# A change to a kernel

A Trainium2 kernel in raw Bass. Each change is traced through the code before it is run; then its result is given, and at the end why.

## The inputs

From the reference program:

~~~python
kernel_name = 'mk_perceiver_d2_seqx_r8_18cf1c'
~~~

The reference program's inputs, by name, type and shape:

~~~text
x: float32 [1, 64, 256]
ctx_512: float32 [1, 6272, 64]
L0_xattn_Wq: float32 [256, 256]
L0_xattn_Wkv_expand: float32 [512, 64]
L0_xattn_Wout: float32 [256, 256]
L0_attn_gamma: float32 [256]
L0_attn_beta: float32 [256]
L0_attn_W_in: float32 [1024, 256]
L0_attn_W_out: float32 [256, 512]
L0_attn_dt: float32 [512]
L0_ffn_Wg: float32 [8, 256, 256]
L0_ffn_Wu: float32 [8, 256, 256]
L0_ffn_Wd: float32 [8, 256, 256]
L0_ffn_Ga: float32 [2, 256, 64]
L0_ffn_Gb: float32 [2, 64, 256]
L0_ffn_Ua: float32 [2, 256, 64]
L0_ffn_Ub: float32 [2, 64, 256]
L0_ffn_Da: float32 [2, 256, 64]
L0_ffn_Db: float32 [2, 64, 256]
L0_ffn_Wr: float32 [256, 8]
L0_ffn_temperature: float32 [1]
L1_xattn_Wq: float32 [2048, 256]
L1_xattn_w_kc_q: float32 [16, 128, 192]
L1_xattn_w_kc_kv: float32 [16, 128, 64]
L1_xattn_W_qr: float32 [16, 192, 64]
L1_xattn_W_kr: float32 [16, 64, 64]
L1_xattn_Wo: float32 [256, 2048]
L1_attn_W_attn: float32 [256, 768]
L1_attn_b_attn: float32 [768]
L1_attn_W_proj: float32 [256, 256]
L1_attn_b_proj: float32 [256]
L1_ffn_router_w: float32 [32, 256]
L1_ffn_w_gate: float32 [32, 256, 96]
L1_ffn_w_up: float32 [32, 256, 96]
L1_ffn_w_down: float32 [32, 96, 256]
~~~

## The kernel

This version passes the check below. Parts that the changes do not touch are left out, as marked.

~~~python
from contextlib import ExitStack
import math
import numpy as np
import concourse.bass as bass
from concourse import mybir
F32 = mybir.dt.float32
F32R = mybir.dt.float32r
BF16 = mybir.dt.bfloat16
ALU = mybir.AluOpType
ACT = mybir.ActivationFunctionType
AX = mybir.AxisListType.X
P = 128
S = 64
D = 256
DC = D // P
EPS = 1e-5
FMAX = float(np.finfo(np.float32).max)
HUGE = 1e30
A_HD, A_NH = 16, 16
B_INNER = 512
C_E, C_F, C_R, C_LORA = 8, 256, 64, 2
GOLDEN_CENTER = 1.0 / math.e
GOLDEN_LOWER = 0.5 - math.log(4.0 / 3.0)
GOLDEN_UPPER = 0.5
CTX, L = 6272, 64
NT = CTX // P
X_H, X_K, X_CQ, X_R = 16, 128, 192, 64
X_HALF = X_CQ // 2
E_HD, E_NH = 8, 32
F_E, F_K, F_I = 32, 8, 96
GRP = 2
GH = X_H // GRP
GQ = GH * S
QT = GQ // P
BODY = 7
NPASS = NT // BODY
KGROUPS = -(-NT // 4)
KEYS_FIRST = 4
KEYS_HALF = 8
KEYS_LAST = 11
CHUNK = BODY * P
HALF = CHUNK // 2
HALVES = ((0, 4), (4, BODY))
F_STEPS = F_E // 4
BANK = 512
C_ID, C_ADDA, C_CAPA, C_ADDE, C_CAPE, C_PAR, C_BLKA, C_BLKE, C_ROPE, C_ONE, C_NH = (
    0, 128, 192, 256, 320, 384, 386, 394, 410, 666, 667)
C_N = 672
def constants():
# ... lines 50 to 64 left out
    sin, cos = rope(S, X_CQ)
    for n, t in enumerate((cos[:, :X_HALF], cos[:, X_HALF:], sin[:, :X_HALF], sin[:, X_HALF:])):
        c[:X_HALF, C_ROPE + n * S:C_ROPE + (n + 1) * S] = t.T
    c[:, C_ONE] = 1.0
    c[:, C_NH] = -0.5
    return c
def rope(length, dim, each=2):
    inv = (1.0 / np.float32(10000.0) ** (np.arange(0, dim, 2, dtype=np.float32) / np.float32(dim)))
    f = np.arange(length, dtype=np.float32)[:, None] * inv.astype(np.float32)[None, :]
    return (np.repeat(np.sin(f), each, axis=-1).astype(np.float32),
            np.repeat(np.cos(f), each, axis=-1).astype(np.float32))
SLOT = (0, 1, 2, 0, 1, 2, 1)
SLOT_AGE = (4, 2, 4, 3, 3, 3, 2)
SPLIT = (0, 1, 2, 3, 0, 1, 2)
SPLIT_AGE = (3, 3, 3, 7, 4, 4, 4)
C_PAIR = (1, 2, 3, 0)
QK_BANK = (5, 3, 4, 5)
QHK_BANK = (6, 7)
QBIG_BANK = ((2, 3), (3, 0))
Q_BANK = (2, 3)
FOLDS_FIRST = 5
FOLD_BANK = (1, 2)
MAX_BANK = (6, 7, 4, 5)
LOW_POOL = (3, 4)
LAG = 2
MAX_AFTER = (1, 1, 1, 1, 1, 1, 2)
NORMS = ("a", "b", "b2", "c", "d", "e", "f")
def low_parts(g, i, j):
    if g == 0 and j in LOW_POOL:
        return "probs_low_pool", i * len(LOW_POOL) + (LOW_POOL.index(j) + 1)
    each = BODY - len(LOW_POOL)
    if g == 0:
        return "probs_low", i * each + (1 + sum(k not in LOW_POOL for k in range(j)))
    return "probs_low", i * BODY + (each * NPASS + j + 1)
W = dict(start=11, xT=4, d_xT=8, a_softmax=3, a_probs=3, a_o=2, a_oT=2, b_norm=10, b_gate=4, c_norm=13,
         max=7, next_max=5, q_rope=4, d_norm=10, max_row=1, den=4, e_norm=13, e_softmax=14, e_probs=1, e_o=2, e_oT=2, f_norm=11)
LOADS = dict(x=1, cst=1, actx=2, awkv=1, awq=1, awo=1, b=3, bw=2, cgu_first=1, lora=3, cgu=1, cdown=1, ctx=1,
             rope=1, wr=2, wo=2, wq=1, kcq=1, fwr=1, ebias=2, ew=2, fgu=1, fdown=1)
def build(nc, dram, out):
    with ExitStack() as ctx:
        base = -(-nc.sbuf_base // 64) * 64
        width = (nc.sbuf_usable_end - base) // 4 - 16
        ctx.enter_context(nc.sbuf_tensor("arena", [P, width], F32))
        def at(name, col, shape, dtype=F32):
            assert col + math.prod(shape[1:]) <= width, name
            return nc.alloc_sbuf_tensor_at(name, shape, dtype, offset=base + 4 * col)
        R1 = 0
        R2 = 12288
        R3 = 20480
# ... lines 114 to 117 left out
        R8 = 42368
        R9 = 45952
        R10 = 49024
        VEC = R10 + C_N + 3 * D + 2 * P
        WORK = VEC + 512
        l0_gu = at("l0_gu", R1, [P, DC, C_E, 2 * C_F])
        l0_down = at("l0_down", R1 + 8192, [P, DC, C_E, D])
        qhk = at("qhk", R1, [P, X_H, S])
        q_lo = at("q_lo", R1 + 1024, [X_HALF, X_H, S])
        q_hi = at("q_hi", R1 + 2048, [X_HALF, X_H, S])
        q_lo_sin = at("q_lo_sin", R1 + 3072, [X_HALF, X_H, S])
        q_hi_sin = at("q_hi_sin", R1 + 4096, [X_HALF, X_H, S])
        l1_gu = at("l1_gu", R1, [P, DC, F_E // 2, 4 * F_I])
        x_wq = at("x_wq", R2, [P, DC, X_H * X_K])
        x_kcq = at("x_kcq", R2 + 4096, [P, X_H, X_CQ])
        x_kckv = at("x_kckv", R2 + 7168, [P, X_H, L])
        l1_down = at("l1_down", R2, [F_I, F_E, D])
        x_wo = at("x_wo", R3, [P, X_H, D])
        att_a = dict(kbd=at("kbd_a", R4, [P, DC, 8, S]), sc=at("sc_a", R4 + 1024, [P, 8, S]),
                     pt=at("pt_a", R4 + 1536, [P, 4, P]))
        x_qk = at("x_qk", R4, [X_HALF, 2, X_H, L])
        e_w = at("e_w", R4, [P, DC, 3 * D])
        e_wp = at("e_wp", R4 + 1536, [P, DC, D])
        turned = at("turned", R5, [P, NT, L])
        a_wq = at("a_wq", R5 + 3136, [P, DC, D])
# ... lines 143 to 157 left out
        q_hh = at("q_hh", R7 + 3328, [P, X_H * S], F32R)
        q_lm = at("q_lm", R7 + 4352, [P, X_H * S], F32R)
# ... lines 160 to 197 left out
        rope_q = cst[0:X_HALF, C_ROPE:C_ROPE + 4 * S].rearrange("p (n s) -> p n s", n=4)
        used = [0]
        def cols(w, rows=P):
            used[0] += w
            assert used[0] <= 512
            return vec[0:rows, used[0] - w:used[0]]
# ... lines 204 to 218 left out
        ps = ctx.enter_context(nc.psum_tensor("ps", [P, 8 * BANK], F32))
        def bank(b, n=BANK, start=0, rows=slice(0, P)):
            return ps[rows, b * BANK + start:b * BANK + start + n]
        sems = {}
        def ev(name):
            if name not in sems:
                sems[name] = ctx.enter_context(nc.semaphore(name))
            return sems[name]
        def loaded(eng, name):
            eng.wait_ge(ev("ld_" + name), 16 * LOADS[name])
        steps = {"dve": 0}
        def mark(ins):
            steps["dve"] += 1
            ins.then_inc(ev("dve_step"), 1)
            return steps["dve"]
        def link(eng, ins):
            eng.wait_ge(ev("dve_step"), mark(ins))
# ... lines 236 to 242 left out
        def _(sp):
            def load(name, dst, src):
                sp.dma_start(dst, src).then_inc(ev("ld_" + name), 16)
            load("x", res[:, :], dram["x"])
            load("cst", cst[:, :], dram["cst"])
# ... lines 248 to 274 left out
            load("ebias", e_bp[:, :], dram["e_bp"].partition_broadcast(S))
            sp.wait_ge(ev("q_low"), GRP)
            sp.wait_ge(ev("wo_fold_psum"), X_H // 2)
            load("ew", e_w[:, :, :], dram["e_w"])
            load("ew", e_wp[:, :, :], dram["e_wp"])
# ... lines 280 to 285 left out
        def _(pool):
            def norm_scale(t):
                pool.wait_ge(ev("variance"), 1 + NORMS.index(t))
                pool.tensor_tensor(rstd, var_eps, cst[0:S, C_NH:C_NH + 1], ALU.pow).then_inc(ev("rstd"), 1)
            loaded(pool, "cst")
            norm_scale("a")
# ... lines 292 to 298 left out
            pool.tensor_tensor(kv[:, :, :].rearrange("p t (f e) -> p t f e", e=2), pairs,
                               cos.unsqueeze(3).broadcast_to([P, NT, half, 2]), ALU.mult).then_inc(ev("rope_cos"), 1)
            for a, b in ((0, half), (half, 0)):
                pool.tensor_tensor(
# ... lines 303 to 306 left out
                if a == 0:
                    norm_scale("c")
            pool.wait_ge(ev("rope_cos"), 1)
            pool.wait_ge(ev("rope_sin"), 2)
            pool.tensor_tensor(kv[:, :, 0:half], kv[:, :, 0:half], turned[:, :, 0:half],
                               ALU.subtract).then_inc(ev("roped"), 1)
            pool.tensor_tensor(kv[:, :, half:L], kv[:, :, half:L], turned[:, :, half:L],
                               ALU.add).then_inc(ev("roped"), 1)
            norm_scale("d")
            def stage_kv(g, i, half):
                a, b = HALVES[half]
                n = i * 2 + (g * 2 * NPASS + half)
                src = kv[:, bass.ds(i * BODY + a, b - a), :] if not isinstance(i, int) else \
                    kv[:, i * BODY + a:i * BODY + b, :]
                free = i * BODY + (g * NT - (BODY - b))
                if not isinstance(free, int) or free > 0:
                    pool.wait_ge(ev("weighted"), free)
                pool.tensor_copy(st_kv[:, a:b, :], src).then_inc(ev("kv_staging"), 1)
                pool.tensor_copy(st_kvh[:, a:b, 0:L], src).then_inc(ev("kv_staging"), 1)
                pool.wait_ge(ev("kv_staging"), 2 * n + 2)
                pool.tensor_tensor(st_kvl[:, a:b, 0:L], st_kv[:, a:b, :], st_kvh[:, a:b, 0:L].bitcast(F32),
                                   ALU.subtract).then_inc(ev("kv_staged"), 1)
            pool.wait_ge(ev("b_done"), 1)
            pool.memset(st_kvh[:, :, L:L + 1].bitcast(F32), 1.0).then_inc(ev("kv_ones"), 1)
            pool.memset(st_kvl[:, :, L:L + 1].bitcast(F32), 0.0).then_inc(ev("kv_ones"), 1)
            def pool_low(i, j):
                pool.wait_ge(ev("probs"), i * BODY + (j + 1))
                pool.tensor_tensor(probs_l[:, SPLIT[j], :], probs[:, SLOT[j], :], probs_h[:, SPLIT[j], :].bitcast(F32),
                                   ALU.subtract).then_inc(ev("probs_low_pool"), 1)
            stage_kv(0, 0, 0)
            stage_kv(0, 0, 1)
            for j in LOW_POOL:
                pool_low(0, j)
            with pool.Fori(1, NPASS) as i:
                stage_kv(0, i, 0)
                stage_kv(0, i, 1)
                for j in LOW_POOL:
                    pool_low(i, j)
            for half in range(2):
                stage_kv(1, 0, half)
            with pool.Fori(1, NPASS) as i:
                for half in range(2):
                    stage_kv(1, i, half)
            norm_scale("e")
            norm_scale("f")
        @block.scalar
        def _(act):
            def softmax_exp(t):
                sc, nh = att[t]["sc"], att[t]["nh"]
                for u in range(2):
                    hs = slice(u * nh // 2, (u + 1) * nh // 2)
                    act.wait_ge(ev(t + "_shifted"), u + 1)
                    act.activation(sc[:, hs, :], sc[:, hs, :], ACT.Exp).then_inc(ev(t + "_exp"), 1)
            def probs_turned(t):
                pairs = att[t]["nh"] // 2
                for u in range(2):
                    act.wait_ge(ev(t + "_probsT_psum"), u + 1)
                    act.activation(att[t]["pt"][:, u * pairs // 2:(u + 1) * pairs // 2, :],
                                   bank(6 + u, pairs // 2 * P).rearrange("p (j q) -> p j q", j=pairs // 2),
                                   ACT.Copy).then_inc(ev(t + "_probsT"), 1)
            act.wait_ge(ev("dt_min"), 1)
            act.activation(dt_e, dt_col, ACT.Exp, bias=dt_min, scale=-1.0).then_inc(ev("dt_exp"), 1)
# ... lines 369 to 373 left out
            for n in range(4):
# ... lines 375 to 378 left out
                act.activation(x_qk[:, n // 2, 8 * (n % 2):8 * (n % 2) + 8, :],
                               bank(QK_BANK[n], rows=slice(0, X_HALF)).rearrange("p (h d) -> p h d", h=8),
                               ACT.Copy).then_inc(ev("qk_fold"), 1)
            act.wait_ge(ev("c_logits"), 1)
            act.wait_ge(ev("temp_inv"), 1)
# ... lines 384 to 390 left out
            for j in range(C_E // 2):
                if j == C_E // 2 - 1:
                    act.wait_ge(ev("lora_x_psum"), 1)
                    act.activation(lora_x[:, :, :], bank(6, 2 * S).rearrange("p (q s) -> p q s", q=2),
                                   ACT.Copy).then_inc(ev("lora_x"), 1)
                act.wait_ge(ev("c_gu"), j + 1)
                act.activation(c_mid[:, j, :], bank(2 + j, C_F), ACT.Silu).then_inc(ev("c_silu"), 1)
            def keys_high(n):
                w = min(4, NT - 4 * n) * P
                act.wait_ge(ev("keysT"), n + 1)
                act.activation(keys[0:L, n * BANK:n * BANK + w], bank(n % 2, w, rows=slice(0, L)),
                               ACT.Copy).then_inc(ev("keys_high"), 1)
            for n in range(2):
                act.wait_ge(ev("c_midT_psum"), n + 1)
                act.activation(c_midT[:, 2 * n:2 * n + 2, :, :],
                               bank(2 + n).rearrange("p (j f q) -> p j f q", j=2, f=2),
                               ACT.Copy).then_inc(ev("c_midT"), 1)
            act.wait_ge(ev("lora_m_psum"), 1)
            act.activation(lora_m[:, :], bank(7, S), ACT.Copy).then_inc(ev("lora_m"), 1)
            for n in range(KEYS_HALF - 1):
                keys_high(n)
            for n in range(2):
                act.wait_ge(ev("qhk_psum"), n + 1)
                act.activation(qhk[:, 8 * n:8 * n + 8, :], bank(QHK_BANK[n]).rearrange("p (h s) -> p h s", h=8),
                               ACT.Copy).then_inc(ev("qhk"), 1)
                if n == 0:
                    for k in range(KEYS_HALF - 1, KEYS_LAST):
                        keys_high(k)
            def queries_high(g):
                q, at_q = bank(Q_BANK[g], GQ, rows=slice(0, L)), slice(g * GQ, (g + 1) * GQ)
                act.wait_ge(ev("q_psum"), g + 1)
                act.activation(q_hh[0:L, at_q], q, ACT.Copy).then_inc(ev("q_high"), 1)
                if g:
                    act.activation(q_hh[L:2 * L, at_q], q, ACT.Copy).then_inc(ev("q_high_twice"), 1)
            queries_high(0)
            for n in range(KEYS_LAST, KGROUPS):
                keys_high(n)
            for n in range(X_H // 2):
                if n == FOLDS_FIRST:
                    queries_high(1)
                act.wait_ge(ev("wo_fold_psum"), n + 1)
                act.activation(x_wo[0:L, 2 * n:2 * n + 2, :],
                               bank(FOLD_BANK[n % 2], rows=slice(0, L)).rearrange("p (h d) -> p h d", h=2),
                               ACT.Copy).then_inc(ev("wo_fold"), 1)
            act.preload_act_table(ACT.Exp)
            for g in range(GRP):
                def exps(i):
                    for j in range(BODY):
                        t = i * BODY + (g * NT + j)
                        scores = bank(1 + SLOT[j], GQ)
                        act.wait_ge(ev("scores"), t + 1)
                        if not (isinstance(t, int) and t < SPLIT_AGE[j]):
                            act.wait_ge(ev("weighted"), t + (1 - SPLIT_AGE[j]))
                        act.activation(probs_h[:, SPLIT[j], :], scores, ACT.Exp).then_inc(ev("probs_high"), 1)
                        if not (isinstance(t, int) and t < SLOT_AGE[j]):
                            last = j - SLOT_AGE[j]
                            if last >= 0:
                                name, n = low_parts(g, i, last)
                            elif isinstance(i, int) and i == 0:
                                name, n = low_parts(g - 1, NPASS - 1, last + BODY)
                            else:
                                name, n = low_parts(g, i - 1, last + BODY)
                            act.wait_ge(ev(name), n)
                        act.activation(probs[:, SLOT[j], :], scores, ACT.Exp).then_inc(ev("probs"), 1)
# ... lines 455 to 458 left out
                act.activation(ctx_un[:, g, :], bank(4 * g, GQ, rows=slice(0, L + 1)),
                               ACT.Copy).then_inc(ev("ctx_un"), 1)
            softmax_exp("e")
            probs_turned("e")
# ... lines 463 to 473 left out
        def _(dve):
            def norm(t, src, dst):
                link(dve, dve.bn_stats(stats, src))
                link(dve, dve.bn_aggr(mean_var, stats))
                dve.tensor_scalar(var_eps, mean_var[:, 1:2], EPS, None, ALU.add).then_inc(ev("variance"), 1)
                dve.wait_ge(ev("rstd"), 1 + NORMS.index(t))
                dve.tensor_scalar(dst, src, mean_var[:, 0:1], rstd, ALU.subtract,
                                  ALU.mult).then_inc(ev("norm"), 1)
            def turned_twice(t, b=0):
                dve.wait_ge(ev(t + "_xT_psum"), 1)
                src = bank(b, 2 * S).rearrange("p (c s) -> p c s", c=DC).unsqueeze(2)
                dve.tensor_copy(xT[:, :, :, :], src.broadcast_to([P, DC, 2, S])).then_inc(ev(t + "_xT"), 1)
            def head_blocks(t):
                a = att[t]
# ... lines 488 to 507 left out
            def queries(t):
                dve.wait_ge(ev(t + "_q_psum"), 1)
                if t == "e":
                    for c in range(DC):
                        dve.tensor_scalar(qT[:, c, :], bank(3, S, c * S), e_bias[:, c:c + 1], att[t]["scale"],
                                          ALU.add, ALU.mult).then_inc(ev(t + "_q"), 1)
                else:
                    dve.tensor_scalar(qT, bank(3, DC * S).rearrange("p (c s) -> p c s", c=DC), att[t]["scale"], None,
                                      ALU.mult).then_inc(ev(t + "_q"), 1)
            def softmax(t):
                a = att[t]
                nh, sc, hd = a["nh"], a["sc"], a["hd"]
                half = nh // 2
                def each(v, hs):
                    return v[:, hs].unsqueeze(2).broadcast_to([P, half, S])
                halves = (slice(0, half), slice(half, nh))
# ... lines 524 to 527 left out
                for u, hs in enumerate(halves):
                    dve.wait_ge(ev("dve_step"), capped[u])
                    link(dve, dve.tensor_reduce(row_max[:, hs], sc[:, hs, :], AX, ALU.max))
                    dve.tensor_tensor(sc[:, hs, :], sc[:, hs, :], each(row_max, hs),
                                      ALU.subtract).then_inc(ev(t + "_shifted"), 1)
                for u, hs in enumerate(halves):
                    dve.wait_ge(ev(t + "_exp"), u + 1)
# ... lines 535 to 543 left out
            def add_halves(done, count, b, last):
                dve.wait_ge(ev(done), count)
                link(dve, dve.tensor_tensor(res[:, :], bank(b, D, rows=slice(0, S)), res[:, :], ALU.add))
                ins = dve.tensor_tensor(res[:, :], bank(b, D, rows=slice(S, 2 * S)), res[:, :], ALU.add)
                if last:
                    ins.then_inc(ev("result"), 1)
                else:
                    link(dve, ins)
# ... lines 552 to 567 left out
            norm("b", res[:, :], nrm[:, :])
            dve.wait_ge(ev("norm"), 1 + NORMS.index("b"))
            norm("b2", nrm[:, :], nrm2[:, :])
            link(dve, dve.tensor_tensor(res[:, :], res[:, :], nrm[:, :], ALU.add))
            dve.wait_ge(ev("b_xT_psum"), 1)
            for c in range(DC):
                dve.tensor_scalar(xT[:, c, 0, :], bank(0, S, c * S), gamma[:, c:c + 1], beta[:, c:c + 1],
                                  ALU.mult, ALU.add).then_inc(ev("b_xT"), 1)
            proj = bank(1, 8 * S).rearrange("p (c s) -> p c s", c=8)
            dve.wait_ge(ev("b_proj"), 1)
            dve.tensor_scalar(b_clip[:, :, :], proj, -15.0, 15.0, ALU.max, ALU.min).then_inc(ev("b_clipped"), 1)
            link(dve, dve.tensor_tensor(b_z[:, :, :], proj[:, 0:4, :],
                                        dt_w.unsqueeze(2).broadcast_to([P, 4, S]), ALU.mult))
# ... lines 581 to 593 left out
            link(dve, dve.tensor_scalar(dist, inh, GOLDEN_CENTER, None, ALU.subtract))
            dve.scalar_tensor_tensor(dist, dist, -1.0, dist, ALU.mult, ALU.max).then_inc(ev("c_dist"), 1)
            dve.wait_ge(ev("c_zone"), 1)
            link(dve, dve.scalar_tensor_tensor(zone, inh, GOLDEN_UPPER, zone, ALU.is_le, ALU.mult))
# ... lines 598 to 610 left out
            link(dve, dve.tensor_scalar(no_expert, no_expert, -1.0, 1.0, ALU.mult, ALU.add))
            link(dve, dve.scalar_tensor_tensor(w_zone, w_zone, no_expert, left[:, 0:C_E], ALU.mult, ALU.add,
                                               accum_out=w_sum))
            link(dve, dve.tensor_scalar(w_sum, w_sum, 1e-8, None, ALU.max))
            link(dve, dve.reciprocal(w_sum, w_sum))
            for half in range(2):
# ... lines 617 to 619 left out
                dve.wait_ge(ev("c_silu"), j + 1)
                dve.scalar_tensor_tensor(c_mid[:, j, :], c_mid[:, j, :], w_c[:, C_PAIR[j]:C_PAIR[j] + 1], bank(2 + j, C_F, C_F),
                                         ALU.mult, ALU.mult).then_inc(ev("c_mid"), 1)
            def keys_low(n):
                w = min(4, NT - 4 * n) * P
                dve.wait_ge(ev("keys_high"), n + 1)
                dve.tensor_tensor(keys[L:2 * L, n * BANK:n * BANK + w], bank(n % 2, w, rows=slice(0, L)),
                                  keys[0:L, n * BANK:n * BANK + w].bitcast(F32),
                                  ALU.subtract).then_inc(ev("keys_low"), 1)
            for n in range(2):
                keys_low(n)
            add_halves("c_sum", 1, 4, False)
            def rotate(n):
                hs = slice(8 * n, 8 * n + 8)
                def tab(k):
                    return rope_q[:, k, :].unsqueeze(1).broadcast_to([X_HALF, 8, S])
                lo, hi = (bank(b, rows=slice(0, X_HALF)).rearrange("p (h s) -> p h s", h=8) for b in QBIG_BANK[n])
                dve.wait_ge(ev("qbig_psum"), n + 1)
                dve.tensor_tensor(q_lo[:, hs, :], lo, tab(0), ALU.mult).then_inc(ev("q_rot"), 1)
                dve.tensor_tensor(q_hi[:, hs, :], hi, tab(1), ALU.mult).then_inc(ev("q_rot"), 1)
                dve.tensor_tensor(q_hi_sin[:, hs, :], hi, tab(2), ALU.mult).then_inc(ev("q_rot"), 1)
                dve.tensor_tensor(q_lo_sin[:, hs, :], lo, tab(3), ALU.mult).then_inc(ev("q_rot"), 1)
                dve.wait_ge(ev("q_rot"), 4 * (n + 1))
                dve.tensor_tensor(q_lo[:, hs, :], q_lo[:, hs, :], q_hi_sin[:, hs, :],
                                  ALU.subtract).then_inc(ev("q_roped"), 1)
                dve.tensor_tensor(q_hi[:, hs, :], q_hi[:, hs, :], q_lo_sin[:, hs, :],
                                  ALU.add).then_inc(ev("q_roped"), 1)
            norm("d", res[:, :], nrm[:, :])
            turned_twice("d", 5)
            for n in range(2, KEYS_HALF + 1):
                keys_low(n)
            dve.memset(st_h1[L:L + 2, :].bitcast(F32), 1.0).then_inc(ev("st_ones"), 1)
            rotate(0)
            for n in range(KEYS_HALF + 1, KGROUPS):
                if n == KEYS_LAST:
                    dve.wait_ge(ev("q_high"), 1)
                    dve.tensor_copy(q_hh[L:2 * L, 0:GQ], q_hh[0:L, 0:GQ].bitcast(F32)).then_inc(ev("q_high_twice"), 1)
                keys_low(n)
            def queries_low(g):
                at_q = slice(g * GQ, (g + 1) * GQ)
                dve.wait_ge(ev("q_high"), g + 1)
                dve.tensor_tensor(q_lm[0:L, at_q], bank(Q_BANK[g], GQ, rows=slice(0, L)),
                                  q_hh[0:L, at_q].bitcast(F32), ALU.subtract).then_inc(ev("q_low"), 1)
            def stage(g, i, half):
                a, b = HALVES[half]
                src = bass.ds(i * CHUNK + a * P, (b - a) * P) if not isinstance(i, int) else \
                    slice(i * CHUNK + a * P, i * CHUNK + b * P)
                free = i * BODY + (g * NT - (BODY - b))
                if not isinstance(free, int) or free > 0:
                    dve.wait_ge(ev("scores"), free)
                dve.tensor_copy(st_hl[:, a * P:b * P], keys[:, src].bitcast(F32)).then_inc(ev("staged"), 1)
                dve.tensor_copy(st_h1[0:L, a * P:b * P], keys[0:L, src].bitcast(F32)).then_inc(ev("staged"), 1)
            def maximum(g, i, m):
                n = i * 2 * QT + (g * 2 * QT * NPASS + m)
                j, k = m // 2, m % 2
                dst = key_max[:, j, bass.ds(i * 2 + k, 1)] if not isinstance(i, int) else \
                    key_max[:, j, 2 * i + k:2 * i + k + 1]
                dve.wait_ge(ev("max_scores"), n + 1)
                dve.tensor_reduce(dst, bank(MAX_BANK[m % 4], HALF), AX, ALU.max).then_inc(ev("key_max"), 1)
            def low(g, i, j):
                if g == 0 and j in LOW_POOL:
                    return
                t = i * BODY + (g * NT + j)
                dve.wait_ge(ev("probs"), t + 1)
                dve.tensor_tensor(probs_l[:, SPLIT[j], :], probs[:, SLOT[j], :],
                                  probs_h[:, SPLIT[j], :].bitcast(F32), ALU.subtract).then_inc(ev("probs_low"), 1)
            def shift(g):
                dve.wait_ge(ev("key_max"), (g + 1) * 2 * QT * NPASS)
                link(dve, dve.tensor_reduce(q_max[:, :], key_max[:, :, :], AX, ALU.max))
                link(dve, dve.tensor_copy(q_max_split[:, :, 0], q_max[:, :]))
                dve.tensor_tensor(q_max_split[:, :, 1], q_max[:, :], q_max_split[:, :, 0].bitcast(F32),
                                  ALU.subtract).then_inc(ev("q_max"), 1)
                dve.wait_ge(ev("q_max_row"), g + 1)
                dve.tensor_scalar(q_lm[L:L + 2, g * GQ:(g + 1) * GQ], bank(5, GQ, rows=slice(L, L + 2)), -1.0,
                                  None, ALU.mult).then_inc(ev("q_shift"), 1)
            def invert_sums(g):
                dve.wait_ge(ev("den_psum"), g + 1)
                if g:
                    dve.wait_ge(ev("den_row"), g)
                dve.reciprocal(den_inv[:, 0:QT], bank(5, QT)).then_inc(ev("den_inv"), 1)
            def weigh(g):
                dve.wait_ge(ev("den_row"), g + 1)
                dve.tensor_tensor(ctx_n[:, g, :], bank(6, GQ, rows=slice(0, L)), ctx_un[0:L, g, :],
                                  ALU.mult).then_inc(ev("ctx_n"), 1)
            for m in range(4):
                maximum(0, 0, m)
            queries_low(0)
            rotate(1)
            for m in range(4, 4 * QT):
                maximum(0, m // (2 * QT), m % (2 * QT))
            queries_low(1)
            with dve.Fori(2, NPASS) as i:
                for m in range(2 * QT):
                    maximum(0, i, m)
            stage(0, 0, 0)
            shift(0)
            for g in range(GRP):
                def turn(i):
                    m = 0
                    for j in range(BODY):
                        if j == 1:
                            stage(g, i, 1)
                        if j == 5:
                            if not (isinstance(i, int) and i == NPASS - 1):
                                stage(g, i + 1, 0)
                            elif g + 1 < GRP:
                                stage(g + 1, 0, 0)
                        low(g, i, j)
                        if g + 1 < GRP:
                            for _ in range(MAX_AFTER[j]):
                                maximum(g + 1, i, m)
                                m += 1
                        if g and isinstance(i, int) and i == 0:
                            if j == 3:
                                invert_sums(g - 1)
                            if j == 4:
                                weigh(g - 1)
# ... lines 737 to 781 left out
        def _(pe):
            def keep_warm(n, b):
                for _ in range(n):
                    pe.matmul(bank(b), warm_data[:, :], warm_data[:, :].unsqueeze(1).broadcast_to([P, BANK // P, P]),
                              start=True, stop=True)
            def turn_x(t, src, norm, b=0, warm=(0, 7)):
                pe.wait_ge(ev("norm"), 1 + NORMS.index(norm))
                for c in range(DC):
                    ins = pe.transpose(bank(b, S, c * S), src[:, c * P:(c + 1) * P], ident[0:S, 0:S])
                ins.then_inc(ev(t + "_xT_psum"), 1)
                keep_warm(*warm)
            def mask_scores(t):
                add = cst[:, att[t]["add"]:att[t]["add"] + S].unsqueeze(1).broadcast_to([P, BANK // S, S])
                for k in range(att[t]["nh"] * S // BANK):
                    pe.matmul(bank(4 + k), ident, add, start=True, stop=False)
            def small_attention(t):
                a = att[t]
                nh, hd, pt = a["nh"], a["hd"], a["pt"]
                pairs = nh // 2
                pe.wait_ge(ev(t + "_q"), DC if t == "e" else 1)
                for c in range(DC):
                    pe.wait_ge(ev(t + "_kbd"), c + 1)
# ... lines 804 to 837 left out
            def fold_keys(n):
                half, hh = n // 2, n % 2
                r = slice(hh * S, hh * S + S)
                loaded(pe, "wr")
                for h in range(8):
                    ins = pe.matmul(bank(QK_BANK[n], L, h * L, rows=slice(0, X_HALF)),
                                    x_wqr[r, h, half * X_HALF:(half + 1) * X_HALF], x_wkr[r, h, :],
                                    start=True, stop=True)
                ins.then_inc(ev("qk_fold_psum"), 1)
# ... lines 847 to 919 left out
            def turn_keys(n):
                if n >= 2:
                    pe.wait_ge(ev("keys_low"), n - 1)
                for t in range(4 * n, min(4 * n + 4, NT)):
                    ins = pe.transpose(bank(n % 2, P, (t % 4) * P, rows=slice(0, L)), kv[:, t, :], ident)
                ins.then_inc(ev("keysT"), 1)
# ... lines 926 to 955 left out
            for n in range(2, KEYS_FIRST):
                turn_keys(n)
                if n == 3:
                    keep_warm(W["d_norm"], 6)
            turn_x("d", nrm, "d", 5, warm=(W["d_xT"], 7))
            loaded(pe, "wq")
            pe.wait_ge(ev("d_xT"), 1)
            def first_queries(g, keys):
                for h in range(GH):
                    for d in range(DC):
                        col = (g * GH + h) * X_K
                        ins = pe.matmul(bank(QHK_BANK[g], S, h * S), x_wq[:, d, col:col + X_K], xT[:, d, 0, :],
                                        start=(d == 0), stop=(d == DC - 1))
                    if h == GH - 1:
                        ins.then_inc(ev("qhk_psum"), 1)
                    if h % 2 and keys + h // 2 < (KEYS_LAST if g else KEYS_HALF):
                        turn_keys(keys + h // 2)
            def wide_queries(g):
                pe.wait_ge(ev("qhk"), g + 1)
                for h in range(GH):
                    for half in range(2):
                        ins = pe.matmul(bank(QBIG_BANK[g][half], S, h * S, rows=slice(0, X_HALF)),
                                        x_kcq[:, g * GH + h, half * X_HALF:(half + 1) * X_HALF],
                                        qhk[:, g * GH + h, :], start=True, stop=True)
                ins.then_inc(ev("qbig_psum"), 1)
            def last_queries(g):
                pe.wait_ge(ev("q_roped"), 2 * (g + 1))
                for h in range(g * GH, (g + 1) * GH):
                    for half, q in ((0, q_lo), (1, q_hi)):
                        ins = pe.matmul(bank(Q_BANK[g], S, (h % GH) * S, rows=slice(0, L)), x_qk[:, half, h, :],
                                        q[:, h, :], start=(half == 0), stop=(half == 1))
                ins.then_inc(ev("q_psum"), 1)
            first_queries(0, KEYS_FIRST)
            turn_keys(KEYS_HALF)
            loaded(pe, "kcq")
            wide_queries(0)
            first_queries(1, KEYS_HALF + 1)
            last_queries(0)
            for n in range(KEYS_LAST, KGROUPS):
                turn_keys(n)
            pe.wait_ge(ev("qhk"), 2)
            def max_scores(g, i, m):
                n = i * 2 * QT + (g * 2 * QT * NPASS + m)
                j, k = m // 2, m % 2
                if not isinstance(n, int) or n >= 4:
                    pe.wait_ge(ev("key_max"), n - 3)
                src = bass.ds(i * CHUNK + k * HALF, HALF) if not isinstance(i, int) else \
                    slice(i * CHUNK + k * HALF, i * CHUNK + (k + 1) * HALF)
                pe.matmul(bank(MAX_BANK[m % 4], HALF), q_hh[:, g * GQ + j * P:g * GQ + (j + 1) * P], keys[:, src],
                          start=True, stop=True).then_inc(ev("max_scores"), 1)
            def max_row(g):
                pe.wait_ge(ev("q_max"), g + 1)
                for j in range(QT):
                    ins = pe.matmul(bank(5, P, j * P, rows=slice(L, L + 2)), q_max_split[:, j, :].bitcast(F32), ident,
                                    start=True, stop=True)
                ins.then_inc(ev("q_max_row"), 1)
            def sums(g):
                pe.wait_ge(ev("ctx_un"), g + 1)
                for n in range(QT):
                    ins = pe.matmul(bank(5, 1, n), ctx_un[L:L + 1, g, n * P:(n + 1) * P],
                                    cst[L:L + 1, C_ONE:C_ONE + 1], start=True, stop=True)
                ins.then_inc(ev("den_psum"), 1)
            def sums_row(g):
                pe.wait_ge(ev("den_inv"), g + 1)
                for j in range(QT):
                    ins = pe.matmul(bank(6, P, j * P, rows=slice(0, L)), den_inv[:, j:j + 1].broadcast_to([P, L]), ident,
                                    start=True, stop=True)
                ins.then_inc(ev("den_row"), 1)
            def output(g):
                pe.wait_ge(ev("ctx_n"), g + 1)
                for h in range(GH):
                    r = slice((h % 2) * S, (h % 2) * S + S)
                    ins = pe.matmul(bank(7, D, rows=r), ctx_n[:, g, h * S:(h + 1) * S], x_wo[0:L, g * GH + h, :],
                                    start=(g == 0 and h < 2), stop=(g == GRP - 1 and h >= GH - 2))
                ins.then_inc(ev("d_sum"), 1)
            def fold_output(n):
                if n >= 2:
                    pe.wait_ge(ev("wo_fold"), n - 1)
                for h in range(2):
                    ins = pe.matmul(bank(FOLD_BANK[n % 2], D, h * D, rows=slice(0, L)), x_kckv[:, 2 * n + h, :],
                                    x_wo[:, 2 * n + h, :], start=True, stop=True)
                ins.then_inc(ev("wo_fold_psum"), 1)
            pe.wait_ge(ev("q_high"), 1)
            pe.wait_ge(ev("q_high_twice"), 1)
            for m in range(4):
                max_scores(0, 0, m)
            pe.wait_ge(ev("keys_low"), KGROUPS)
            wide_queries(1)
            loaded(pe, "wo")
            pe.wait_ge(ev("q_low"), 1)
            for k in range(FOLDS_FIRST):
                fold_output(k)
                if 4 + k < 2 * QT:
                    max_scores(0, 0, 4 + k)
            for m in range(2):
                max_scores(0, 1, m)
            last_queries(1)
            for m in range(2, 4):
                max_scores(0, 1, m)
            for k in range(FOLDS_FIRST, X_H // 2):
                max_scores(0, 1, k - 1)
                fold_output(k)
            max_scores(0, 1, 2 * QT - 1)
            with pe.Fori(2, NPASS) as i:
                for m in range(2 * QT):
                    max_scores(0, i, m)
            pe.wait_ge(ev("wo_fold"), X_H // 2)
            pe.wait_ge(ev("q_low"), GRP)
            keep_warm(W["max"], 1)
            max_row(0)
            keep_warm(W["max_row"], 1)
            for g in range(GRP):
                at_q = slice(g * GQ, (g + 1) * GQ)
                def weight(t, i, j, first, last):
                    acc, p_h, p_l = bank(4 * g, GQ, rows=slice(0, L + 1)), probs_h[:, SPLIT[j], :], probs_l[:, SPLIT[j], :]
                    pe.wait_ge(ev("probs_high"), t + 1)
                    pe.matmul(acc, st_kvh[:, j, :], p_h, start=first, stop=False)
                    pe.matmul(acc, st_kvl[:, j, :], p_h, start=False, stop=False)
                    name, n = low_parts(g, i, j)
                    pe.wait_ge(ev(name), n)
                    pe.matmul(acc, st_kvh[:, j, :], p_l, start=False, stop=last).then_inc(ev("weighted"), 1)
                def scores_begin(i, j):
                    t = i * BODY + (g * NT + j)
                    if j in (0, 4):
                        pe.wait_ge(ev("staged"), i * 4 + (g * 4 * NPASS + (2 if j == 0 else 4)))
                    if not (isinstance(t, int) and t < SLOT_AGE[j]):
                        pe.wait_ge(ev("probs"), t + (1 - SLOT_AGE[j]))
                    pe.matmul(bank(1 + SLOT[j], GQ), st_hl[:, j * P:(j + 1) * P], q_hh[:, at_q], start=True, stop=False)
                def passes(i):
                    first = isinstance(i, int) and i == 0
                    m = 0
                    for j in range(BODY):
# ... lines 1088 to 1092 left out
                        if not (first and j < LAG):
                            if (j - LAG) % BODY in (0, 4):
                                pe.wait_ge(ev("kv_staged"), i * 2 + (g * 2 * NPASS + (1 if j == LAG else 2)))
                            weight(t - LAG, i if j >= LAG else i - 1, (j - LAG) % BODY, first and j == LAG, False)
                        if g + 1 < GRP:
# ... lines 1098 to 1118 left out
                if g + 1 < GRP:
                    pe.wait_ge(ev("key_max"), (g + 2) * 2 * QT * NPASS - 3)
                    keep_warm(W["next_max"], 6)
                    max_row(g + 1)
# ... lines 1123 to 1153 left out
            def gate_up(u):
                if u >= 2:
                    pe.wait_ge(ev("f_mid"), 2 * u - 2)
                for d in range(DC):
                    for e in range(2):
                        ins = pe.matmul(bank(2 + u % 2, 4 * F_I, rows=slice(e * S, e * S + S)), xT[:, d, 0, :],
                                        l1_gu[:, d, 2 * u + e, :], start=(d == 0), stop=(d == DC - 1))
                ins.then_inc(ev("f_gu"), 1)
            def turn_mid(u):
                if u >= 2:
                    pe.wait_ge(ev("f_midT"), u - 1)
                for j in range(2):
                    pe.wait_ge(ev("f_mid"), 2 * u + j + 1)
                    ins = pe.transpose(bank(6 + u % 2, P, j * P, rows=slice(0, F_I)), f_mid[:, u % 2, j, :], ident)
                ins.then_inc(ev("f_midT_psum"), 1)
            def down(u):
                pe.wait_ge(ev("f_midT"), u + 1)
                for j in range(2):
                    for e in range(2):
                        ins = pe.matmul(bank(0, D, rows=slice(e * S, e * S + S)), f_midT[:, u % 2, j, e * S:e * S + S],
                                        l1_down[:, 4 * u + 2 * j + e, :], start=(u + j == 0),
                                        stop=(u == F_STEPS - 1 and j == 1))
                ins.then_inc(ev("f_down"), 1)
# ... lines 1177 to 1184 left out
def kernel(**inputs):
# ... lines 1186 to 1188 left out
    def rows(w):
        return w.reshape((w.shape[0] // P, P) + w.shape[1:]).swapaxes(0, 1)
    def halves(w):
        n = w.shape[0] // 2
        return w.reshape(2, n, *w.shape[1:]).transpose(0, 2, 1, 3).reshape(2 * w.shape[1], n, w.shape[2])
# ... lines 1194 to 1235 left out
    dram = {k: nc.dram_tensor(k, v.shape, F32, kind="ExternalInput").ap() for k, v in data.items()}
    out = nc.dram_tensor("out", (S, D), F32, kind="ExternalOutput").ap()
# ... lines 1238 to 1241 left out
~~~

## The check

Each version is built for the chip and then run in the instruction-level simulator with its race detector on. The run must end, and the outputs must be finite and agree with the reference within bounds. A version can fail by a data race, a semaphore race, a deadlock, NaN or inf, wrong values, a read of memory that it has not written, or a refusal by the build. The simulator fills memory that was never written with NaN and refuses most reads of bytes that still belong to an earlier tile. The race detector takes semaphore waits and drains, with what follows from them, as order. Queue order serves between TensorE's matmuls and transposes, except in the row-tile case below; on another engine it does not order a compute instruction's write after an earlier compute instruction's read, whatever the distance. It also counts as data races, when nothing orders them, two engines on one PSUM bank and 32-partition quadrant, reads included; two matmuls from different row tiles of one tiling mode into one bank and quadrant; and two Pool instructions in which different Q7 cores both read or both write the same 16 partitions, the cores being counted from each operand's start partition. A wait on an engine's compute instruction covers its earlier compute instructions. Most reads of SBUF or PSUM bytes last written under another tensor's name are refused, padding included.

## Change 1, to the kernel above

~~~diff
--- before.py
+++ after.py
@@ -82,7 +82,9 @@
 QHK_BANK = (6, 7)
 QBIG_BANK = ((2, 3), (3, 0))
 Q_BANK = (2, 3)
-FOLDS_FIRST = 5
+PEELED = 4
+FOLD_BEFORE = tuple(8 + 5 * k // 2 for k in range(X_H // 2))
+QUERIES_BEFORE = 29
 FOLD_BANK = (1, 2)
 MAX_BANK = (6, 7, 4, 5)
 LOW_POOL = (3, 4)
@@ -97,7 +99,7 @@
         return "probs_low", i * each + (1 + sum(k not in LOW_POOL for k in range(j)))
     return "probs_low", i * BODY + (each * NPASS + j + 1)
 W = dict(start=11, xT=4, d_xT=8, a_softmax=3, a_probs=3, a_o=2, a_oT=2, b_norm=10, b_gate=4, c_norm=13,
-         max=7, next_max=5, q_rope=4, d_norm=10, max_row=1, den=4, e_norm=13, e_softmax=14, e_probs=1, e_o=2, e_oT=2, f_norm=11)
+         max=6, next_max=5, q_rope=4, d_norm=10, max_row=1, den=4, e_norm=13, e_softmax=14, e_probs=1, e_o=2, e_oT=2, f_norm=11)
 LOADS = dict(x=1, cst=1, actx=2, awkv=1, awq=1, awo=1, b=3, bw=2, cgu_first=1, lora=3, cgu=1, cdown=1, ctx=1,
              rope=1, wr=2, wo=2, wq=1, kcq=1, fwr=1, ebias=2, ew=2, fgu=1, fdown=1)
 def build(nc, dram, out):
@@ -127,6 +129,8 @@
         q_hi = at("q_hi", R1 + 2048, [X_HALF, X_H, S])
         q_lo_sin = at("q_lo_sin", R1 + 3072, [X_HALF, X_H, S])
         q_hi_sin = at("q_hi_sin", R1 + 4096, [X_HALF, X_H, S])
+        q_full = at("q_full", R1 + 6144, [L, GRP, GQ])
+        q_wide = at("q_wide", R1 + 5120, [X_HALF, 2, GH, S])
         l1_gu = at("l1_gu", R1, [P, DC, F_E // 2, 4 * F_I])
         x_wq = at("x_wq", R2, [P, DC, X_H * X_K])
         x_kcq = at("x_kcq", R2 + 4096, [P, X_H, X_CQ])
@@ -335,6 +339,24 @@
                                    ALU.subtract).then_inc(ev("probs_low_pool"), 1)
             stage_kv(0, 0, 0)
             stage_kv(0, 0, 1)
+            def queries_low(g):
+                at_q = slice(g * GQ, (g + 1) * GQ)
+                pool.wait_ge(ev("q_full"), g + 1)
+                pool.tensor_tensor(q_lm[0:L, at_q], q_full[:, g, :], q_hh[0:L, at_q].bitcast(F32),
+                                   ALU.subtract).then_inc(ev("q_low"), 1)
+            queries_low(0)
+            hs = slice(GH, 2 * GH)
+            pool.wait_ge(ev("q_wide"), 2)
+            for dst, half, k in ((q_lo, 0, 0), (q_hi_sin, 1, 2), (q_hi, 1, 1), (q_lo_sin, 0, 3)):
+                pool.tensor_tensor(dst[:, hs, :], q_wide[:, half, :, :],
+                                   rope_q[:, k, :].unsqueeze(1).broadcast_to([X_HALF, GH, S]),
+                                   ALU.mult).then_inc(ev("q_rot_pool"), 1)
+            pool.wait_ge(ev("q_rot_pool"), 4)
+            pool.tensor_tensor(q_lo[:, hs, :], q_lo[:, hs, :], q_hi_sin[:, hs, :],
+                               ALU.subtract).then_inc(ev("q_roped"), 1)
+            pool.tensor_tensor(q_hi[:, hs, :], q_hi[:, hs, :], q_lo_sin[:, hs, :],
+                               ALU.add).then_inc(ev("q_roped"), 1)
+            queries_low(1)
             for j in LOW_POOL:
                 pool_low(0, j)
             with pool.Fori(1, NPASS) as i:
@@ -422,16 +444,25 @@
                 act.activation(q_hh[0:L, at_q], q, ACT.Copy).then_inc(ev("q_high"), 1)
                 if g:
                     act.activation(q_hh[L:2 * L, at_q], q, ACT.Copy).then_inc(ev("q_high_twice"), 1)
+            def queries_full(g):
+                act.activation(q_full[:, g, :], bank(Q_BANK[g], GQ, rows=slice(0, L)),
+                               ACT.Copy).then_inc(ev("q_full"), 1)
             queries_high(0)
             for n in range(KEYS_LAST, KGROUPS):
                 keys_high(n)
+            queries_full(0)
+            act.wait_ge(ev("qbig_psum"), 2)
+            for half in range(2):
+                act.activation(q_wide[:, half, :, :],
+                               bank(QBIG_BANK[1][half], rows=slice(0, X_HALF)).rearrange("p (h s) -> p h s", h=GH),
+                               ACT.Copy).then_inc(ev("q_wide"), 1)
             for n in range(X_H // 2):
-                if n == FOLDS_FIRST:
-                    queries_high(1)
                 act.wait_ge(ev("wo_fold_psum"), n + 1)
                 act.activation(x_wo[0:L, 2 * n:2 * n + 2, :],
                                bank(FOLD_BANK[n % 2], rows=slice(0, L)).rearrange("p (h d) -> p h d", h=2),
                                ACT.Copy).then_inc(ev("wo_fold"), 1)
+            queries_high(1)
+            queries_full(1)
             act.preload_act_table(ACT.Exp)
             for g in range(GRP):
                 def exps(i):
@@ -629,17 +660,17 @@
             for n in range(2):
                 keys_low(n)
             add_halves("c_sum", 1, 4, False)
-            def rotate(n):
-                hs = slice(8 * n, 8 * n + 8)
+            def rotate():
+                hs = slice(0, GH)
                 def tab(k):
-                    return rope_q[:, k, :].unsqueeze(1).broadcast_to([X_HALF, 8, S])
-                lo, hi = (bank(b, rows=slice(0, X_HALF)).rearrange("p (h s) -> p h s", h=8) for b in QBIG_BANK[n])
-                dve.wait_ge(ev("qbig_psum"), n + 1)
+                    return rope_q[:, k, :].unsqueeze(1).broadcast_to([X_HALF, GH, S])
+                lo, hi = (bank(b, rows=slice(0, X_HALF)).rearrange("p (h s) -> p h s", h=GH) for b in QBIG_BANK[0])
+                dve.wait_ge(ev("qbig_psum"), 1)
                 dve.tensor_tensor(q_lo[:, hs, :], lo, tab(0), ALU.mult).then_inc(ev("q_rot"), 1)
                 dve.tensor_tensor(q_hi[:, hs, :], hi, tab(1), ALU.mult).then_inc(ev("q_rot"), 1)
                 dve.tensor_tensor(q_hi_sin[:, hs, :], hi, tab(2), ALU.mult).then_inc(ev("q_rot"), 1)
                 dve.tensor_tensor(q_lo_sin[:, hs, :], lo, tab(3), ALU.mult).then_inc(ev("q_rot"), 1)
-                dve.wait_ge(ev("q_rot"), 4 * (n + 1))
+                dve.wait_ge(ev("q_rot"), 4)
                 dve.tensor_tensor(q_lo[:, hs, :], q_lo[:, hs, :], q_hi_sin[:, hs, :],
                                   ALU.subtract).then_inc(ev("q_roped"), 1)
                 dve.tensor_tensor(q_hi[:, hs, :], q_hi[:, hs, :], q_lo_sin[:, hs, :],
@@ -649,17 +680,12 @@
             for n in range(2, KEYS_HALF + 1):
                 keys_low(n)
             dve.memset(st_h1[L:L + 2, :].bitcast(F32), 1.0).then_inc(ev("st_ones"), 1)
-            rotate(0)
+            rotate()
             for n in range(KEYS_HALF + 1, KGROUPS):
                 if n == KEYS_LAST:
                     dve.wait_ge(ev("q_high"), 1)
                     dve.tensor_copy(q_hh[L:2 * L, 0:GQ], q_hh[0:L, 0:GQ].bitcast(F32)).then_inc(ev("q_high_twice"), 1)
                 keys_low(n)
-            def queries_low(g):
-                at_q = slice(g * GQ, (g + 1) * GQ)
-                dve.wait_ge(ev("q_high"), g + 1)
-                dve.tensor_tensor(q_lm[0:L, at_q], bank(Q_BANK[g], GQ, rows=slice(0, L)),
-                                  q_hh[0:L, at_q].bitcast(F32), ALU.subtract).then_inc(ev("q_low"), 1)
             def stage(g, i, half):
                 a, b = HALVES[half]
                 src = bass.ds(i * CHUNK + a * P, (b - a) * P) if not isinstance(i, int) else \
@@ -689,6 +715,8 @@
                 link(dve, dve.tensor_copy(q_max_split[:, :, 0], q_max[:, :]))
                 dve.tensor_tensor(q_max_split[:, :, 1], q_max[:, :], q_max_split[:, :, 0].bitcast(F32),
                                   ALU.subtract).then_inc(ev("q_max"), 1)
+                if g == 0:
+                    stage(0, 0, 0)
                 dve.wait_ge(ev("q_max_row"), g + 1)
                 dve.tensor_scalar(q_lm[L:L + 2, g * GQ:(g + 1) * GQ], bank(5, GQ, rows=slice(L, L + 2)), -1.0,
                                   None, ALU.mult).then_inc(ev("q_shift"), 1)
@@ -703,15 +731,11 @@
                                   ALU.mult).then_inc(ev("ctx_n"), 1)
             for m in range(4):
                 maximum(0, 0, m)
-            queries_low(0)
-            rotate(1)
-            for m in range(4, 4 * QT):
-                maximum(0, m // (2 * QT), m % (2 * QT))
-            queries_low(1)
-            with dve.Fori(2, NPASS) as i:
+            for n in range(4, PEELED * 2 * QT):
+                maximum(0, n // (2 * QT), n % (2 * QT))
+            with dve.Fori(PEELED, NPASS) as i:
                 for m in range(2 * QT):
                     maximum(0, i, m)
-            stage(0, 0, 0)
             shift(0)
             for g in range(GRP):
                 def turn(i):
@@ -970,14 +994,15 @@
                         ins.then_inc(ev("qhk_psum"), 1)
                     if h % 2 and keys + h // 2 < (KEYS_LAST if g else KEYS_HALF):
                         turn_keys(keys + h // 2)
-            def wide_queries(g):
+            def wide_queries(g, part=range(GH)):
                 pe.wait_ge(ev("qhk"), g + 1)
-                for h in range(GH):
+                for h in part:
                     for half in range(2):
                         ins = pe.matmul(bank(QBIG_BANK[g][half], S, h * S, rows=slice(0, X_HALF)),
                                         x_kcq[:, g * GH + h, half * X_HALF:(half + 1) * X_HALF],
                                         qhk[:, g * GH + h, :], start=True, stop=True)
-                ins.then_inc(ev("qbig_psum"), 1)
+                if GH - 1 in part:
+                    ins.then_inc(ev("qbig_psum"), 1)
             def last_queries(g):
                 pe.wait_ge(ev("q_roped"), 2 * (g + 1))
                 for h in range(g * GH, (g + 1) * GH):
@@ -1040,23 +1065,19 @@
             for m in range(4):
                 max_scores(0, 0, m)
             pe.wait_ge(ev("keys_low"), KGROUPS)
-            wide_queries(1)
+            wide_queries(1, range(GH // 2))
+            for m in range(4, 6):
+                max_scores(0, 0, m)
+            wide_queries(1, range(GH // 2, GH))
             loaded(pe, "wo")
-            pe.wait_ge(ev("q_low"), 1)
-            for k in range(FOLDS_FIRST):
-                fold_output(k)
-                if 4 + k < 2 * QT:
-                    max_scores(0, 0, 4 + k)
-            for m in range(2):
-                max_scores(0, 1, m)
-            last_queries(1)
-            for m in range(2, 4):
-                max_scores(0, 1, m)
-            for k in range(FOLDS_FIRST, X_H // 2):
-                max_scores(0, 1, k - 1)
-                fold_output(k)
-            max_scores(0, 1, 2 * QT - 1)
-            with pe.Fori(2, NPASS) as i:
+            pe.wait_ge(ev("q_full"), 1)
+            for n in range(6, PEELED * 2 * QT):
+                if n in FOLD_BEFORE:
+                    fold_output(FOLD_BEFORE.index(n))
+                if n == QUERIES_BEFORE:
+                    last_queries(1)
+                max_scores(0, n // (2 * QT), n % (2 * QT))
+            with pe.Fori(PEELED, NPASS) as i:
                 for m in range(2 * QT):
                     max_scores(0, i, m)
             pe.wait_ge(ev("wo_fold"), X_H // 2)
~~~

### Trace

1. Hunks in order.
   - Constants: `FOLDS_FIRST` goes; `PEELED = 4`, `FOLD_BEFORE` and `QUERIES_BEFORE = 29` come.
   - `W["max"]` goes from 7 to 6.
   - New SBUF tensors `q_full` (R1+6144) and `q_wide` (R1+5120).
   - Pool gains `queries_low` and the second rotation (semaphores `q_full`, `q_wide`, `q_rot_pool`, `q_roped`, `q_low`).
   - ACT gains `queries_full` and the `q_wide` copies, and `queries_high(1)` moves behind the folds.
   - DVE `rotate` covers only heads 0 to 7, `queries_low` leaves DVE, `stage(0, 0, 0)` moves into `shift(0)`, and the maximum loop peels 4 passes.
   - PE: `wide_queries` takes a part, and folds, `last_queries(1)` and `max_scores` are interleaved anew.

2. Space. `q_hi_sin` is R1+4096 plus 16*64 = 1024 columns, ending at 5120. `q_wide` holds 2*8*64 = 1024 columns, 5120 to 6144. `q_full` holds 2*512 = 1024, 6144 to 7168. R2 is at 12288. The printed R1 aliases are `l0_gu` (0 to 8192), `l0_down` (8192 on) and `l1_gu` (0 to 12288). Declarations in the omitted lines 143 to 157 and 160 to 197 cannot be checked.

3. Are the old `l0_gu` reads finished before the new writes? ACT writes `q_full` 0 after `q_psum` 1, and `q_wide` after `act.wait_ge(ev("qbig_psum"), 2)`. Both increments come from PE instructions after the gate-up matmuls of layer c, and ACT itself waited for `c_gu` 4. Ordered.

4. Can the `l1_gu` load overwrite `q_full` or `q_wide` too soon? SP runs `sp.wait_ge(ev("q_low"), GRP)` before the `ew` loads. The `fgu` load line lies in 280 to 285, apparently, since LOADS lists it after `ew`. `q_low` 2 is Pool's last read of `q_full`, and all its `q_wide` reads are earlier. That wait suffices for a load behind it.

5. Pool operands. All are SBUF: `q_wide[:, half, :, :]` is [96, 8, 64] and `rope_q[:, k, :]` broadcasts to the same shape. The Trainium skill's PSUM page forbids GpSimd any PSUM operand; the ACT copies are what make this legal. Every operand starts at partition 0, so the Q7 cores match. `cst` was awaited at the head of Pool. The loop variable `half` replaces the earlier L//2 value, but every later use is a parameter or a fresh loop variable.

6. Pool dependences. Four products each raise `q_rot_pool`, and `pool.wait_ge(ev("q_rot_pool"), 4)` precedes the in-place subtract and add. The subtract touches `q_lo` and `q_hi_sin`, the add touches `q_hi` and `q_lo_sin`: disjoint. Values: lo*tab0 - hi*tab2 and hi*tab1 + lo*tab3, as before. DVE writes heads 0 to 7, Pool 8 to 15.

7. Is `q_roped` now a semaphore race, with DVE and Pool both raising it? `last_queries(0)` waits for 2. Pool's increments need `q_wide` 2, which needs `qbig_psum` 2, which PE issues in `wide_queries(1)`, after the `last_queries(0)` wait has passed. So only DVE's pair can meet the first wait. `last_queries(1)` waits for 4, which needs all. `q_rot` reaches 4 and its only printed wait is 4.

8. `queries_low` on Pool. `q_full` g+1 comes from ACT after `queries_high(g)`, so the wait covers the write of `q_hh[0:L]`. Does anyone rely on `q_shift` implying DVE's old write of `q_lm[0:L]`? PE has its own `pe.wait_ge(ev("q_low"), GRP)` before the score loop, so both groups are covered. Earlier users of the `q_lm` bytes: Pool's wait reaches ACT, then `q_psum` 1, PE, and DVE up to `rotate()`. DVE's shift writes rows 64 and 65 only.

9. PSUM bank 2. `last_queries(0)` fills it; ACT reads it in `queries_high(0)` and `queries_full(0)`. PE overwrites it in `fold_output(1)`, at n = 10, after `pe.wait_ge(ev("q_full"), 1)`. DVE read it only in `rotate()`, before `q_roped` 2. The removed PE wait on `q_low` 1 protected this bank, and its replacement covers the remaining reader.

10. Banks 3 and 0. `wide_queries(1)` writes them after `q_roped` 2 (bank 3 reads done) and `keys_low` 13 (bank 0 reads done). ACT copies both, raising `q_wide` to 2. `last_queries(1)` rewrites bank 3 after `q_roped` 4, which follows Pool's wait on `q_wide`. ACT's `queries_high(1)` and `queries_full(1)` read bank 3, and later score writes come after `q_low` 2. Bank 0's next shown use in this phase, accumulation, is later too. DVE is on banks 4 to 7 meanwhile: no shared bank.

11. Split `wide_queries`. Part range(4) raises nothing; range(4, 8) contains 7 and raises once. Group 0 uses the default of eight heads. `max_scores` 4 and 5 between the halves write banks 6 and 7 after `key_max` 1 and 2. Each wide matmul is a complete group, so the has_written bits cleared by starts cost nothing.

12. Loop counts. QT = 4, NPASS = 7. PE issues n = 0 to 3, 4 to 5, 6 to 31, then i = 4 to 6 gives 32 to 55. DVE issues 0 to 3, 4 to 31, then 32 to 55. Middle trip n = 20: wait `key_max` 17, bank 6, whose n = 16 contents are read. Last n = 55: wait 52, bank 5. `FOLD_BEFORE` is 8, 10, 13, 15, 18, 20, 23, 25: eight distinct values within 6 to 31, so all folds occur, and 29 is reached once.

13. Is there a cycle? PE at 13 wants `wo_fold` 1. ACT gets there after `keys_high(12)`, `q_full` 1 and `q_wide` 2, all from PE work already issued. PE at n = 29 wants `q_roped` 4: Pool needs `q_full` 1 and `q_wide` 2 only, and its preceding `stage_kv(0, 0, *)` wait only on `kv_staging`, since `free` is -3 and 0. ACT then waits for `q_psum` 2 after eight folds, the last of which PE issued at n = 25. PE next wants `wo_fold` 8 and `q_low` 2; both follow. DVE needs only `max_scores`. No cycle.

14. `stage(0, 0, 0)` inside `shift(0)`. It runs once, guarded by `g == 0`, so `staged` still totals the same. It stands after the `q_max` increment and before the wait for `q_max_row`; `max_row(0)` needs only `q_max`. The `keys` rows DVE wrote reach it through `keys_low` 13, PE, and `max_scores`. PE's first scores wait for `staged` 2. The move is later than before, so buffer reuse only gains order.

15. `keep_warm(6, 1)` writes bank 1 after `wo_fold` 8, so ACT's last read of it is over. `q_high_twice` 1 is DVE's; ACT's increment follows `q_psum` 2, after PE's wait on it.

16. Weighing. The riskiest new access is Pool's rotation with ACT's staging copies: `q_wide` 2 and `q_rot_pool` 4 order it, and `q_full` 1 guards bank 2 against the folds. What remains is a hidden alias in R1+5120 to 7168 or a hidden wait on the old `q_rot` count, and nothing printed shows either. The forecast is that the version passes.

Verdict before the run: it passes the check (chance of passing: 88 in 100).

### Result

The version passed the check.

## Why change 1 passed

A near version failed with a data race:

~~~text
PsumBankConflict: PSUM bank conflict (core 0): DVE READ(ps) and the earlier Activation READ(ps) both use PSUM bank 3, partitions 0-31, and nothing orders them: the earlier instruction is Activation instruction #50 and engine DVE is only synchronized with Activation instructions through #49.
Prior Instruction I-433 : ACT Activation out=[dt.float32r@q_hh_87_set+66048:[[1024, 64], [1, 512]]] in=[dt.float32@ps_set+1536:[[4096, 64], [1, 512]], 0, 1, 0] func=ActivationFunctionType.Copy  update:S[q_high_twice]++1
[cut]
~~~

From that version to this one (the hunks that bear on the fault; 2 others are left out):

~~~diff
--- before.py
+++ after.py
@@ -127,4 +130,5 @@
         q_lo_sin = at("q_lo_sin", R1 + 3072, [X_HALF, X_H, S])
         q_hi_sin = at("q_hi_sin", R1 + 4096, [X_HALF, X_H, S])
+        q_full = at("q_full", R1 + 6144, [L, GRP, GQ])
         q_wide = at("q_wide", R1 + 5120, [X_HALF, 2, GH, S])
         l1_gu = at("l1_gu", R1, [P, DC, F_E // 2, 4 * F_I])
@@ -336,4 +340,10 @@
             stage_kv(0, 0, 0)
             stage_kv(0, 0, 1)
+            def queries_low(g):
+                at_q = slice(g * GQ, (g + 1) * GQ)
+                pool.wait_ge(ev("q_full"), g + 1)
+                pool.tensor_tensor(q_lm[0:L, at_q], q_full[:, g, :], q_hh[0:L, at_q].bitcast(F32),
+                                   ALU.subtract).then_inc(ev("q_low"), 1)
+            queries_low(0)
             hs = slice(GH, 2 * GH)
             pool.wait_ge(ev("q_wide"), 2)
@@ -347,4 +357,5 @@
             pool.tensor_tensor(q_hi[:, hs, :], q_hi[:, hs, :], q_lo_sin[:, hs, :],
                                ALU.add).then_inc(ev("q_roped"), 1)
+            queries_low(1)
             for j in LOW_POOL:
                 pool_low(0, j)
@@ -434,7 +445,11 @@
                 if g:
                     act.activation(q_hh[L:2 * L, at_q], q, ACT.Copy).then_inc(ev("q_high_twice"), 1)
+            def queries_full(g):
+                act.activation(q_full[:, g, :], bank(Q_BANK[g], GQ, rows=slice(0, L)),
+                               ACT.Copy).then_inc(ev("q_full"), 1)
             queries_high(0)
             for n in range(KEYS_LAST, KGROUPS):
                 keys_high(n)
+            queries_full(0)
             act.wait_ge(ev("qbig_psum"), 2)
             for half in range(2):
@@ -448,4 +463,5 @@
                                ACT.Copy).then_inc(ev("wo_fold"), 1)
             queries_high(1)
+            queries_full(1)
             act.preload_act_table(ACT.Exp)
             for g in range(GRP):
@@ -671,9 +687,4 @@
                     dve.tensor_copy(q_hh[L:2 * L, 0:GQ], q_hh[0:L, 0:GQ].bitcast(F32)).then_inc(ev("q_high_twice"), 1)
                 keys_low(n)
-            def queries_low(g):
-                at_q = slice(g * GQ, (g + 1) * GQ)
-                dve.wait_ge(ev("q_high"), g + 1)
-                dve.tensor_tensor(q_lm[0:L, at_q], bank(Q_BANK[g], GQ, rows=slice(0, L)),
-                                  q_hh[0:L, at_q].bitcast(F32), ALU.subtract).then_inc(ev("q_low"), 1)
             def stage(g, i, half):
                 a, b = HALVES[half]
@@ -721,9 +732,7 @@
             for m in range(4):
                 maximum(0, 0, m)
-            queries_low(0)
-            for m in range(4, 4 * QT):
-                maximum(0, m // (2 * QT), m % (2 * QT))
-            queries_low(1)
-            with dve.Fori(2, NPASS) as i:
+            for n in range(4, PEELED * 2 * QT):
+                maximum(0, n // (2 * QT), n % (2 * QT))
+            with dve.Fori(PEELED, NPASS) as i:
                 for m in range(2 * QT):
                     maximum(0, i, m)
@@ -1056,14 +1066,17 @@
                 max_scores(0, 0, m)
             pe.wait_ge(ev("keys_low"), KGROUPS)
-            wide_queries(1)
+            wide_queries(1, range(GH // 2))
+            for m in range(4, 6):
+                max_scores(0, 0, m)
+            wide_queries(1, range(GH // 2, GH))
             loaded(pe, "wo")
-            pe.wait_ge(ev("q_low"), 1)
-            for k in range(X_H // 2):
-                fold_output(k)
-                max_scores(0, 0, 4 + k) if 4 + k < 2 * QT else max_scores(0, 1, 4 + k - 2 * QT)
-            for m in range(4, 2 * QT):
-                max_scores(0, 1, m)
-            last_queries(1)
-            with pe.Fori(2, NPASS) as i:
+            pe.wait_ge(ev("q_full"), 1)
+            for n in range(6, PEELED * 2 * QT):
+                if n in FOLD_BEFORE:
+                    fold_output(FOLD_BEFORE.index(n))
+                if n == QUERIES_BEFORE:
+                    last_queries(1)
+                max_scores(0, n // (2 * QT), n % (2 * QT))
+            with pe.Fori(PEELED, NPASS) as i:
                 for m in range(2 * QT):
                     max_scores(0, i, m)
~~~

The easiest place to break was PSUM bank 3. `queries_high(1)` reads it twice, raising `q_high` and then `q_high_twice`. In the near version DVE's `queries_low(1)` also read that bank, after `dve.wait_ge(ev("q_high"), g + 1)`. That wait covers only the first copy. The message agrees: the earlier access is the copy that updates `q_high_twice`, instruction #50, and DVE is synchronized only through #49, likely the `q_high` copy. The DVE reader is likely that subtract.

The deciding rule comes from the check and the message: two engines on one bank and quadrant need an order, reads included. The PSUM skill page agrees and reports such read pairs colliding on trn2.

The starting kernel had the same DVE read, but ACT ran `queries_high(1)` before fold copy 5. `fold_output(7)` waited for `wo_fold` 6, and DVE waited for the later `max_scores` 16, so both copies were covered. Putting `queries_high(1)` behind all folds lost that chain.

Here `act.activation(q_full[:, g, :], bank(Q_BANK[g], GQ, rows=slice(0, L)),` makes ACT the sole reader of the finished queries. Pool subtracts from SBUF after `pool.wait_ge(ev("q_full"), g + 1)`, and DVE stays on banks 4 to 7 while ACT reads bank 3. `pe.wait_ge(ev("q_full"), 1)` guards bank 2 before the folds overwrite it.

The trace in hindsight. The forecast was right. Step 10 decided it, with step 9 for bank 2: the finished queries are read by ACT alone, in bank 3 while DVE works on banks 4 to 7. Step 9 has one false phrase, "DVE read it only in rotate()": the `c_mid` product also reads bank 2 through `bank(2 + j, C_F, C_F)` at j = 0, long before `last_queries(0)` fills it, so the conclusion stands. Recounted and correct: eight folds at 8, 10, 13, 15, 18, 20, 23, 25; 56 maxima; waits of 17 at n = 20 and 52 at n = 55. Steps 2 and 4 left aliases and the place of the `fgu` load to left-out lines; the pass shows no fault in either under the simulator.

To carry over. When a copy that reads a PSUM bank twice is moved later on its queue, check that every other engine reading that bank waits for the last of the reads, not just for the first one's semaphore, and look for a transitive wait that the move removes.
